# A change to a kernel

A Trainium2 kernel in Tile. Each change is traced through the code before it is run; then its result is given, and at the end why.

## The kernel

This version passes the check below.

~~~python
from contextlib import ExitStack
import concourse.bass as bass
import concourse.tile as tile
from concourse import mybir
from concourse.masks import make_identity
from concourse._compat import with_exitstack
F32 = mybir.dt.float32
F16 = mybir.dt.float16
BF16 = mybir.dt.bfloat16
F32R = mybir.dt.float32r
I32 = mybir.dt.int32
AF = mybir.ActivationFunctionType
OP = mybir.AluOpType
AX = mybir.AxisListType
P = 128
EPS = 1e-5
RSQRT_SEED = float(0x5F3759DF)
@with_exitstack
def gnn_kernel(
    ctx: ExitStack,
    tc: tile.TileContext,
    x: bass.AP,
    src: bass.AP,
    dst: bass.AP,
    cond: bass.AP,
    bn_w: bass.AP,
    bn_b: bass.AP,
    gcn_in_w: bass.AP,
    gcn_in_b: bass.AP,
    gcn_out_w: bass.AP,
    gcn_out_b: bass.AP,
    Wq: bass.AP,
    Wk: bass.AP,
    Wv: bass.AP,
    Wo: bass.AP,
    ln2_w: bass.AP,
    ln2_b: bass.AP,
    ln3_w: bass.AP,
    ln3_b: bass.AP,
    geglu_w: bass.AP,
    geglu_b: bass.AP,
    ffo_w: bass.AP,
    ffo_b: bass.AP,
    out: bass.AP,
):
    nc = tc.nc
    N, D = x.shape
    E = src.shape[0]
    BS, M, DC = cond.shape
    L = Wq.shape[0]
    DFF = ffo_w.shape[1]
    H = 8
    DH = D // H
    NB = N // P
    KC = D // P
    HP = H // 2
    ET = E // P
    NPG = N // BS
    NG = NB
    R = DFF // D
    MB = M // P
    assert (D, DC, DH, NPG) == (512, 512, 64, 64) and M == 256
    const = ctx.enter_context(tc.tile_pool(name="const", bufs=1))
    slots = ctx.enter_context(tc.tile_pool(name="slots", bufs=36))
    work = ctx.enter_context(tc.tile_pool(name="work", bufs=10))
    hpool = ctx.enter_context(tc.tile_pool(name="hpool", bufs=1))
    rows = ctx.enter_context(tc.tile_pool(name="rows", bufs=2))
    small = ctx.enter_context(tc.tile_pool(name="small", bufs=4))
    dram = ctx.enter_context(tc.tile_pool(name="dram", bufs=1, space=bass.MemoryType.DRAM))
    psum = ctx.enter_context(tc.tile_pool(name="psum", bufs=8, space=bass.MemoryType.PSUM))
    def bank(name):
        return psum.tile([P, 512], F32, tag="bank", name=name)
    def t512(name, dtype=F32):
        return work.tile([P, 512], dtype, tag="t512", name=name)
    def slot(name):
        return slots.tile([P, 2, 512], F32, tag="slot", name=name)
    def slots_of(n, name):
        return [slot(f"{name}_{i}") for i in range(n)]
    def load_w(w2d, name):
        w = slots_of(2, name)
        for i in range(2):
            load_w.last = nc.sync.dma_start(
                w[i], w2d[2 * i * P:2 * (i + 1) * P, :].rearrange("(k p) f -> p k f", p=P)
            )
        return w
    def load_row(vec, offset, name):
        t = rows.tile([P, D], F32, tag="row", name=name)
        nc.sync.dma_start(
            t, bass.AP(tensor=vec.tensor, offset=vec.offset + offset, ap=[[0, P], [1, D]])
        )
        return t
    def four(t):
        return t.rearrange("p (a b) -> p a b", a=4)
    def rsqrt(var, name, eps=0.0):
        k = var.shape[1]
        def t(n, dtype=F32):
            return small.tile([P, k], dtype, tag=f"rs_{n}{k}", name=f"{n}_{name}",
                              bufs=4 if k == 1 else 2)
        v = t("v")
        nc.vector.tensor_scalar(v, var, float(eps), None, OP.add)
        y = t("y")
        nc.vector.tensor_scalar(y.bitcast(I32), v.bitcast(I32), -0.5, RSQRT_SEED, OP.mult, OP.add)
        for i in range(3):
            a = t("a")
            nc.vector.scalar_tensor_tensor(a, y, -0.5, v, OP.mult, OP.mult)
            b = t("b")
            nc.vector.tensor_tensor(b, a, y, OP.mult)
            y2 = t("y")
            nc.vector.scalar_tensor_tensor(y2, b, 1.5, y, OP.add, OP.mult)
            y = y2
        return y
    def moments(xts, name, kept=None):
        n = len(xts)
        mv = kept
        if mv is None:
            mv = small.tile([P, 2 * n], F32, tag=f"mv{n}", name=f"mv_{name}", bufs=2)
        for i, xt in enumerate(xts):
            st = small.tile([P, 6], F32, tag="st", name=f"st_{name}_{i}")
            nc.vector.bn_stats(st, xt)
            nc.vector.bn_aggr(mv[:, 2 * i:2 * i + 2], st)
        return mv, rsqrt(mv.rearrange("p (n c) -> p n c", c=2)[:, :, 1], name, EPS)
    def scaled(xts, mv, rstd, name, to=None):
        xns = []
        for i, xt in enumerate(xts):
            xn = to[i] if to else t512(f"xn_{name}_{i}")
            nc.vector.tensor_scalar(xn, xt, mv[:, 2 * i:2 * i + 1], rstd[:, i:i + 1],
                                    OP.subtract, OP.mult)
            xns.append(xn)
        return xns
    def normalised(xts, name):
        return scaled(xts, *moments(xts, name), name)
    def transposed(t, name):
        pt = bank(f"tr_{name}")
        for k in range(4):
            transposed.last = nc.tensor.transpose(pt[:, k * P:(k + 1) * P],
                                                  t[:, k * P:(k + 1) * P], ident)
        return pt
    ident = const.tile([P, P], F32, name="ident")
    make_identity(nc, ident)
    ones = const.tile([P, 1], F32, name="ones")
    nc.vector.memset(ones, 1.0)
    cols = const.tile([P, 4 * L * KC + 2 * KC], F32, name="cols")
    gcols = const.tile([P, L * 2 * DFF // P], F32, name="gcols")
    dinv = const.tile([P, NB], F32, name="dinv")
    x_mean = const.tile([P, 2, NB], F32, name="x_mean")
    x_root = const.tile([P, NB], F32, name="x_root")
    c_dram = dram.tile([NB, P, N], F32, name="c_dram")
    left_dram = dram.tile([NB, P, N], F32, name="left_dram")
    LN2W, LN2B, LN3W, LN3B = (i * L * KC for i in range(4))
    BNW = 4 * L * KC
    BNB = BNW + KC
    hall = hpool.tile([P, NB, D], F32, name="hall")
    h = [hall[:, nb, :] for nb in range(NB)]
    cond_dram = dram.tile([NG, P, 7 * 512], F32, name="cond_dram")
    def sums_of_b(t, b11, b12, b21, b22, t1, t2, t4, t_last=None):
        t.tensor_tensor(t1, b12, b11, OP.subtract)
        t.tensor_tensor(b12, b22, b12, OP.subtract)
        t.tensor_tensor(t2, b22, t1, OP.subtract)
        (t_last or t).tensor_tensor(t4, b21, t2, OP.subtract)
    def sums_of_a(t, a11, a12, a21, a22, s1, s2, s4):
        t.tensor_tensor(s1, a21, a22, OP.add)
        t.tensor_tensor(a21, a11, a21, OP.subtract)
        t.tensor_tensor(s2, s1, a11, OP.subtract)
        t.tensor_tensor(s4, a12, s2, OP.subtract)
    def halves_of(t):
        return t.rearrange("p (a b) -> p a b", a=2)
    def cond_blocks(t):
        b = [halves_of(t[i][:, j, :]) for i in range(4) for j in range(2)]
        return [b[0], b[1], b[3], b[6], b[4], b[5], b[2]]
    def turn_cond(g, by=(0, 1)):
        t = slots_of(4, f"ct_0_{g}")
        tiles = raw_conds.pop(g)
        for i, ctile in enumerate(tiles):
            pt = transposed(ctile, f"cond_{g}_{i}")
            r0 = (i % MB) * P
            to = t[i // MB].rearrange("p a (b c) -> p a b c", b=2)[:, :, :, r0:r0 + P]
            of = pt.rearrange("p (a b c) -> p a b c", a=2, b=2)
            if by[i % 2]:
                nc.vector.tensor_copy(to, of)
            else:
                nc.scalar.copy(to, of)
        return t
    def sum_cond(g, t):
        b = [t[i][:, j, :] for i in range(4) for j in range(2)]
        sums_of_b(nc.gpsimd, b[0], b[2], b[1], b[3], b[4], b[5], b[6])
        unsaved.append((g, t))
    def prepare_cond(g):
        t = turn_cond(g)
        sum_cond(g, t)
        return cond_blocks(t)
    unsaved, raw_conds = [], {}
    def fetch_cond(g):
        if g < NG:
            raw_conds[g] = [t512(f"cond_{g}_{i}") for i in range(2 * MB)]
            for i, ctile in enumerate(raw_conds[g]):
                nc.sync.dma_start(
                    ctile, cond[2 * g + i // MB, (i % MB) * P:(i % MB + 1) * P, :]
                )
    def save_conds():
        while unsaved:
            g, t = unsaved.pop()
            for i in range(4):
                to = cond_dram[g][:, 1024 * i:min(1024 * (i + 1), 3584)]
                nc.sync.dma_start(to, t[i].rearrange("p a b -> p (a b)")[:, :to.shape[1]])
    def load_cond(l, g):
        t = slots_of(4, f"ct_{l}_{g}")
        for i in range(4):
            of = cond_dram[g][:, 1024 * i:min(1024 * (i + 1), 3584)]
            nc.sync.dma_start(t[i].rearrange("p a b -> p (a b)")[:, :of.shape[1]], of)
        return cond_blocks(t)
    def next_cond(l, g):
        if g < NG:
            conds[l, g] = load_cond(l, g) if l else prepare_cond(g)
    conds = {}
    def blocks_of_w(w):
        return [w[k][:, :, d * M:(d + 1) * M] for d in range(2) for k in range(2)]
    def multiply(to, left, right, cols_of, start):
        for n, (l0, l1, r0, r1) in enumerate(cols_of):
            at = to if len(cols_of) == 1 else to[:, n * (r1 - r0):(n + 1) * (r1 - r0)]
            for k in range(2):
                nc.tensor.matmul(at, left[:, k, l0:l1], right[:, k, r0:r1],
                                 start=start and n == 0 and k == 0,
                                 stop=n == len(cols_of) - 1 and k == 1, skip_group_check=True)
    def blocks_out(t):
        return [t[d][:, :, b * M:(b + 1) * M] for d in range(2) for b in range(2)]
    def of_k(w, right):
        return lambda i, to, start: multiply(
            to, w[i], right[i], [(c * P, (c + 1) * P, 0, M) for c in range(2)], start)
    def of_v(w, right):
        return lambda i, to, start: multiply(
            to, right[i], w[i], [(c * P, (c + 1) * P, 0, M) for c in range(2)], start)
    def begin(l, g, x, of, s1):
        t = slots_of(2, f"{x}_{l}_{g}")
        a = bank(f"pa_{x}_{l}_{g}")
        of(0, a, True)
        nc.scalar.copy(s1, a)
        yield t, s1
        of(1, a, False)
        nc.scalar.copy(blocks_out(t)[0], halves_of(a))
    graph = ExitStack()
    gp = graph.enter_context(tc.tile_pool(name="graph", bufs=1))
    edges_i = gp.tile([ET, 2, P], I32, name="edges_i")
    nc.sync.dma_start(edges_i[:, 0, :], src.rearrange("(t p) -> t p", p=P))
    nc.scalar.dma_start(edges_i[:, 1, :], dst.rearrange("(t p) -> t p", p=P))
    xs = slots_of(NB // 2, "x")
    xb = [xs[nb // 2][:, nb % 2, :] for nb in range(NB)]
    for nb in range(NB):
        (nc.scalar if nb % 2 else nc.sync).dma_start(xb[nb], x[nb * P:(nb + 1) * P, :])
    fetch_cond(0)
    raw_wk = load_w(Wk[0], "wk_0")
    w_in = load_w(gcn_in_w, "w_in")
    raw_wv = load_w(Wv[0], "wv_0")
    fetch_cond(1)
    ids_f = slot("ids_f").rearrange("p a b -> p (a b)")
    numbered = nc.gpsimd.iota(ids_f, pattern=[[1, N]], base=0, channel_multiplier=0,
                   allow_small_or_imprecise_dtypes=True)
    ids = gp.tile([P, N], F16, name="ids")
    tid = gp.tile([P, 1], I32, name="tid")
    nc.gpsimd.iota(tid, pattern=[[0, 1]], base=0, channel_multiplier=1)
    n_cols = cols.shape[1]
    prow = gp.tile([n_cols, P], F32, name="prow")
    at = 0
    for vec in (ln2_w, ln2_b, ln3_w, ln3_b):
        nc.gpsimd.dma_start(prow[at:at + L * KC, :], vec.rearrange("l (k p) -> (l k) p", p=P))
        at += L * KC
    for vec in (bn_w, bn_b):
        nc.gpsimd.dma_start(prow[at:at + KC, :], vec.rearrange("(k p) -> k p", p=P))
        at += KC
    grow = gp.tile([P, P], F32, name="grow")
    nc.gpsimd.dma_start(grow, geglu_b.rearrange("l (c p) -> (l c) p", p=P))
    WIN = 48
    AHEAD = (WIN - N // ET) // 2
    first_of = [min(max(t * (N // ET) - AHEAD, 0), N - WIN) for t in range(ET)]
    edges_f = gp.tile([ET, 3, P], F32, name="edges_f")
    nc.vector.tensor_copy(edges_f[:, 2, :], edges_i[:, 1, :])
    first = gp.tile([P, 2], F32, name="first")
    nc.vector.tensor_scalar(first[:, 0:1], tid, float(N // ET), float(-AHEAD), OP.mult, OP.add)
    nc.vector.tensor_scalar(first[:, 0:1], first[:, 0:1], 0.0, float(N - WIN), OP.max, OP.min)
    nc.vector.tensor_scalar(first[:, 1:2], first[:, 0:1], float(WIN), None, OP.add)
    part_i = gp.tile([ET, 2, P], I32, name="part_i")
    nc.vector.tensor_scalar(part_i[:, 0, :], edges_i[:, 0, :], P - 1, None, OP.bitwise_and)
    nc.vector.tensor_scalar(part_i[:, 1, :], edges_i[:, 0, :], 7, None, OP.logical_shift_right)
    high = gp.tile([ET, P], F32, name="high")
    nc.vector.tensor_copy(high, part_i[:, 1, :])
    nc.vector.tensor_copy(edges_f[:, 0, :], part_i[:, 0, :])
    nc.vector.scalar_tensor_tensor(edges_f[:, 1, :], high, float(WIN), edges_f[:, 2, :],
                                   OP.mult, OP.add)
    nc.vector.tensor_scalar(edges_f[:, 1, :], edges_f[:, 1, :], first[:, 0:1], None, OP.subtract)
    ends = gp.tile([P, 2], F32, name="ends")
    nc.vector.tensor_reduce(ends[:, 0:1], edges_f[:, 2, :], AX.X, OP.min)
    nc.vector.tensor_reduce(ends[:, 1:2], edges_f[:, 2, :], AX.X, OP.max)
    outside = gp.tile([P, 2], F32, name="outside")
    nc.vector.tensor_tensor(outside[:, 0:1], ends[:, 0:1], first[:, 0:1], OP.is_lt)
    outside_last = nc.vector.tensor_tensor(outside[:, 1:2], ends[:, 1:2], first[:, 1:2], OP.is_ge)
    pe = bank("edges")
    for i in range(2):
        nc.tensor.transpose(pe[:, i * P:(i + 1) * P], edges_f[:, i, :], ident)
    pout = bank("outside")
    nc.tensor.matmul(pout[:1, :2], ones, outside, start=True, stop=True)
    pc = bank("pc")
    nc.tensor.transpose(pc[:, :n_cols], prow, ident[:n_cols, :n_cols])
    pg = bank("pg")
    nc.tensor.transpose(pg[:, :P], grow, ident)
    edges_t = gp.tile([P, 2, ET], F32, name="edges_t")
    nc.scalar.copy(edges_t, pe[:, :2 * P].rearrange("p (a b) -> p a b", a=2))
    low_t, key_t = edges_t[:, 0, :], edges_t[:, 1, :]
    minus_low = gp.tile([P, ET], F32, name="minus_low")
    nc.scalar.mul(minus_low, pe[:, :P], -1.0)
    n_out = gp.tile([1, 2], F32, name="n_out")
    nc.vector.tensor_copy(n_out, pout[:1, :2])
    total_out = gp.tile([1, 1], I32, name="total_out")
    nc.vector.tensor_tensor(total_out, n_out[:, 0:1], n_out[:, 1:2], OP.add)
    nc.scalar.copy(cols, pc[:, :n_cols])
    nc.scalar.copy(gcols, pg[:, :P])
    ids_made = nc.scalar.copy(ids, ids_f)
    (_, load_act, load_pe, load_dve, _), (unsorted,) = nc.values_load_multi_w_load_instructions(total_out, min_val=0,
                                                                   max_val=2 * P)
    with tc.issue_after(load_pe.ins), tc.issue_after(load_act.ins):
        turned = [turn_cond(0, (0, 0))]
    cond_turned = transposed.last
    h0T = [slots_of(2, f"h0T{i}") for i in range(2)]
    with tc.issue_after(outside_last.ins):
        mean, root = moments(xb, "x", x_mean.rearrange("p a b -> p (a b)"))
    with tc.issue_after(numbered.ins):
        nc.gpsimd.tensor_copy(x_root, root)
    for nb, xn in enumerate(scaled(xb, mean, root, "x", xb)):
        with tc.issue_after(cond_turned.ins):
            pt = transposed(xn, f"x{nb}")
        c0 = (nb % 4) * P
        for k in range(2):
            with tc.issue_after(ids_made.ins):
                nc.scalar.activation(h0T[nb // 4][k][:, :, c0:c0 + P],
                                     four(pt)[:, 2 * k:2 * k + 2, :], AF.Relu)
    bmv = small.tile([P, KC, 2], F32, tag="bmv", name="bmv", bufs=1)
    bst = small.tile([P, KC, 2, 6], F32, tag="bst", name="bst", bufs=1)
    for i in range(2):
        for k in range(KC):
            nc.vector.bn_stats(bst[:, k, i, :], h0T[i][k // 2][:, k % 2, :])
    for k in range(KC):
        nc.vector.bn_aggr(bmv[:, k, :], bst[:, k, :, :].rearrange("p a b -> p (a b)"))
    brs = rsqrt(bmv[:, :, 1], "bn", EPS)
    bscale, bmean, bshift = (small.tile([P, KC], F32, tag=f"{n}", name=f"{n}", bufs=1)
                             for n in ("bscale", "bmean", "bshift"))
    nc.vector.tensor_tensor(bscale, brs, cols[:, BNW:BNW + KC], OP.mult)
    nc.vector.tensor_tensor(bmean, bmv[:, :, 0], bscale, OP.mult)
    nc.vector.tensor_tensor(bshift, cols[:, BNB:BNB + KC], bmean, OP.subtract)
    for i in range(2):
        for k in range(KC):
            hk = h0T[i][k // 2][:, k % 2, :]
            if k % 2:
                scaled_last = nc.vector.tensor_scalar(hk, hk, bscale[:, k:k + 1],
                                                      bshift[:, k:k + 1], OP.mult, OP.add)
            else:
                shifted_last = nc.scalar.activation(hk, hk, AF.Identity, bias=bshift[:, k:k + 1],
                                                    scale=bscale[:, k:k + 1])
    def project_steps(nb, hT, w, name, emit):
        ph = bank(f"hw_{name}_{nb}")
        c0 = (nb % 4) * P
        for k in range(KC):
            nc.tensor.matmul(ph, hT[nb // 4][k // 2][:, k % 2, c0:c0 + P],
                             w[k // 2][:, k % 2, :], start=(k == 0), stop=(k == KC - 1),
                             skip_group_check=True)
            yield
        emit(nb, ph)
    def project_block(*args):
        for _ in project_steps(*args):
            pass
    def rows_of(name):
        pairs = slots_of(NB // 2, name)
        return [pairs[nb // 2][:, nb % 2, :] for nb in range(NB)]
    def by_sources(t):
        return t.rearrange("p a (s n) -> p (a s) n", n=P)
    C = slots_of(NB, "c")
    counts = [by_sources(c.bitcast(F32R)) for c in C]
    ident_16 = gp.tile([P, P], BF16, name="ident_16")
    nc.gpsimd.tensor_copy(ident_16, ident)
    sums = slot("sums")
    sums_t = sums.rearrange("p a b -> p (a b)")
    pdeg = bank("deg")
    HALF = P // 2
    def degrees(d, of, part):
        nc.vector.tensor_tensor(part, of[:, 0, :], of[:, 1, :], OP.add)
        nc.vector.tensor_tensor(part[:, :2 * P], part[:, :2 * P], part[:, 2 * P:], OP.add)
        of_d = sums_t[:, d * P:(d + 1) * P]
        nc.vector.tensor_tensor(of_d, part[:, :P], part[:, P:2 * P], OP.add)
        nc.tensor.matmul(pdeg[:, d:d + 1], of_d, ones, start=True, stop=True,
                         skip_group_check=True)
    def low_hot(t, name):
        hot = gp.tile([P, P], BF16, tag="low", name=name, bufs=5)
        nc.vector.tensor_scalar(hot, ids[:, :P], low_t[:, t:t + 1], None, OP.is_equal)
        return hot
    def low_hots(t, n):
        off = gp.tile([P, n, P], BF16, tag="off", name=f"off_{t}", bufs=2)
        for i in range(n):
            nc.scalar.activation(off[:, i, :], ids[:, :P], AF.Abs, bias=minus_low[:, t + i:t + i + 1])
        nc.scalar.activation(off, off, AF.Relu, bias=1.0, scale=-1.0)
        return [off[:, i, :] for i in range(n)]
    acc, counted, lows = {}, {}, {}
    def touched(t):
        f = first_of[t]
        return range(f // HALF, (f + WIN - 1) // HALF + 1)
    def count(t):
        if t % 8 == 0:
            lows.update(zip(range(t + 4, t + 8), low_hots(t + 4, 4)))
        low = lows.pop(t) if t in lows else low_hot(t, f"lo_{t}")
        hot = gp.tile([P, NB, WIN], BF16, tag="hot", name=f"hot_{t}", bufs=10)
        nc.vector.tensor_scalar(hot.rearrange("p s n -> p (s n)"), ids[:, :NB * WIN],
                                key_t[:, t:t + 1], None, OP.is_equal)
        for j in touched(t):
            begun = j in acc
            if not begun:
                acc[j] = bank(f"cs_{j}")
            done = t + 1 == ET or j not in touched(t + 1)
            n0, n1 = max(first_of[t], j * HALF), min(first_of[t] + WIN, (j + 1) * HALF)
            to = acc[j].rearrange("p (s n) -> p s n", n=HALF)
            if done:
                nc.tensor.matmul(to[:, j // 2, :], ident_16,
                                 ident_16[:, j % 2 * HALF:(j % 2 + 1) * HALF],
                                 start=False, stop=False, skip_group_check=True)
            nc.tensor.matmul(to[:, :, n0 - j * HALF:n1 - j * HALF],
                             low, hot[:, :, n0 - first_of[t]:n1 - first_of[t]],
                             start=not begun, stop=done, skip_group_check=True)
            if done:
                nc.scalar.copy(counts[j // 2][:, :, j % 2 * HALF:(j % 2 + 1) * HALF], to)
                counted[j] = t
        for j, when in list(counted.items()):
            if t - when >= 8:
                if j % 2:
                    degrees(j // 2, C[j // 2], t512(f"part_{j // 2}"))
                del counted[j]
    def count_any():
        pe = bank("edges_any")
        for i, of in enumerate((edges_f[:, 2, :], high)):
            nc.tensor.transpose(pe[:, i * P:(i + 1) * P], of, ident)
        both = hall[:, 0, :2 * ET].rearrange("p (a t) -> p a t", a=2)
        nc.vector.tensor_copy(both, pe[:, :2 * P].rearrange("p (a b) -> p a b", a=2))
        masks = by_sources(hall[:, 1:3, :])
        for s in range(NB):
            nc.vector.tensor_scalar(masks[:, s, :], both[:, 1, :], float(s), None, OP.is_equal)
        for quarter in range(4):
            of = [bank(f"ca_{quarter}_{s}") for s in range(4)]
            n0 = quarter * 2 * P
            for t in range(ET):
                low = low_hot(t, f"la_{quarter}_{t}")
                for s in range(NB):
                    hot = gp.tile([P, 2 * P], BF16, tag="hot", name=f"ha_{quarter}_{t}_{s}",
                                  bufs=10)
                    nc.vector.tensor_scalar(hot, ids[:, n0:n0 + 2 * P], both[:, 0, t:t + 1],
                                            masks[:, s, t:t + 1], OP.is_equal, OP.mult)
                    c0 = s % 2 * 2 * P
                    nc.tensor.matmul(of[s // 2][:, c0:c0 + 2 * P], low, hot,
                                     start=(t == 0 and s % 2 == 0),
                                     stop=(t == ET - 1 and s % 2 == 1), skip_group_check=True)
            for q in range(2):
                d = 2 * quarter + q
                c0 = (d % 2 * 2 + q) * P
                nc.tensor.matmul(of[d // 2][:, c0:c0 + P], ident_16, ident_16,
                                 start=False, stop=True, skip_group_check=True)
            whole = [hall[:, 3:5, :], hall[:, 5:7, :]]
            for s in range(4):
                for i in range(2):
                    for q in range(2):
                        nc.scalar.copy(by_sources(whole[q])[:, 2 * s + i, :],
                                       of[s][:, (2 * i + q) * P:(2 * i + q + 1) * P])
            for q in range(2):
                d = 2 * quarter + q
                degrees(d, whole[q], hall[:, 7, :])
                nc.scalar.copy(C[d].bitcast(F32R), whole[q])
                nc.vector.tensor_tensor(whole[q], whole[q], C[d], OP.subtract)
                nc.sync.dma_start(left_dram[d].rearrange("p (a b) -> p a b", a=2), whole[q])
        root = rsqrt(pdeg[:, :NB], "deg_any")
        begin_h()
        add_left(sums, [hs_in], h, root, "in")
    def begin_h():
        nc.sync.dma_start(hall, bass.AP(tensor=gcn_in_b.tensor, offset=gcn_in_b.offset,
                                        ap=[[0, P], [0, NB], [1, D]]))
    def add_left(left, parts, to, root, name):
        for d in range(NB):
            nc.sync.dma_start(left.rearrange("p a b -> p (a b)"), left_dram[d])
            pl = bank(f"left_{name}_{d}")
            for s in range(NB):
                of = by_sources(left)[:, s, :]
                if len(parts) == 1:
                    nc.vector.tensor_scalar(of, of, root[:, s:s + 1], None, OP.mult)
                for i, part in enumerate(parts):
                    nc.tensor.matmul(pl, of, part[s], start=(s == 0 and i == 0),
                                     stop=(s == NB - 1 and i == len(parts) - 1))
            nc.vector.scalar_tensor_tensor(to[d], pl, root[:, d:d + 1], to[d], OP.mult, OP.add)
    begin_h()
    hs_in = rows_of("hs_in")
    steps = (step for nb in range(NB)
             for step in project_steps(nb, h0T, w_in, "in",
                                       lambda nb, ph: nc.scalar.copy(hs_in[nb], ph)))
    firsts = slot("firsts")
    conds[0, 0] = cond_blocks(turned[0])
    begun = list(begin(0, 0, "kT", of_k(blocks_of_w(raw_wk), conds[0, 0]), firsts[:, 0, :]))
    first_values = begin(0, 0, "v", of_v(blocks_of_w(raw_wv), conds[0, 0]), firsts[:, 1, :])
    turned.append(turn_cond(1, (0, 0)))
    conds[0, 1] = cond_blocks(turned[1])
    with ExitStack() as behind:
        for begun_by in (scaled_last, shifted_last):
            behind.enter_context(tc.issue_after(begun_by.ins))
        for t in range(ET):
            if t % (ET // (NB * KC)) == 0:
                next(steps)
            count(t)
        for _ in steps:
            pass
        begun.append(next(first_values))
        with tc.issue_after(load_dve.ins):
            for j in counted:
                if j % 2:
                    degrees(j // 2, C[j // 2], t512(f"part_{j // 2}"))
    with tc.If(unsorted > 0):
        count_any()
    root = rsqrt(pdeg[:, :NB], "deg")
    for _ in first_values:
        pass
    def of_twelve_bits(rows):
        return [t.bitcast(F32R) for t in rows]
    def aggregate(parts, name, emit):
        for ds in [(0, 1), *((d,) for d in range(2, NB))]:
            pa = [bank(f"agg_{name}_{d}") for d in ds]
            for s in range(NB):
                for d, to in zip(ds, pa):
                    for i, part in enumerate(parts):
                        nc.tensor.matmul(to, counts[d][:, s, :], part[s],
                                         start=(s == 0 and i == 0),
                                         stop=(s == NB - 1 and i == 1))
            for d, to in zip(ds, pa):
                emit(d, to)
    graph.close()
    parts_pool = graph.enter_context(tc.tile_pool(name="parts", bufs=NB))
    high_rows = [parts_pool.tile([P, 512], F32, tag="high", name=f"high_{nb}") for nb in range(NB)]
    parts_in = of_twelve_bits(high_rows), of_twelve_bits(rows_of("hs_low"))
    for nb in range(NB):
        own, hi = hs_in[nb], high_rows[nb]
        if nb == NB - 1:
            nc.scalar.mul(own, own, root[:, nb:nb + 1])
            nc.scalar.copy(parts_in[0][nb], own)
            last_low = nc.gpsimd.tensor_tensor(parts_in[1][nb], own, hi, OP.subtract)
        else:
            nc.scalar.mul(parts_in[0][nb], own, root[:, nb:nb + 1])
            nc.vector.scalar_tensor_tensor(parts_in[1][nb], own, root[:, nb:nb + 1], hi,
                                           OP.mult, OP.subtract)
    nc.gpsimd.tensor_copy(dinv, root)
    with tc.issue_after(last_low.ins):
        sum_cond(0, turned[0])
    def into_h(d, pa):
        nc.vector.scalar_tensor_tensor(h[d], pa, root[:, d:d + 1], h[d], OP.mult, OP.add)
    def acc_tile(name):
        return accs.tile([P, 512], F32, tag="acc", name=name)
    def norm(blocks, name):
        return dict(zip(blocks, normalised([h[nb] for nb in blocks], name)))
    def turn(xn, to_halves, c0, wcol, bcol, name, by=(0, 1)):
        pt = transposed(xn, name)
        for k in range(KC):
            to = to_halves[k // 2][:, k % 2, c0:c0 + P]
            of = pt[:, k * P:(k + 1) * P]
            w, b = cols[:, wcol + k:wcol + k + 1], cols[:, bcol + k:bcol + k + 1]
            if by[k % 2]:
                nc.vector.tensor_scalar(to, of, w, b, OP.mult, OP.add)
            else:
                nc.scalar.activation(to, of, AF.Identity, bias=b, scale=w)
    def weight_sums(w, name):
        s = slots_of(2, name)
        blk = blocks_of_w(w)
        s1, s2, s4 = (halves_of(s[i // 2][:, i % 2, :]) for i in range(3))
        sums_of_a(nc.gpsimd, *blk, s1, s2, s4)
        return [blk[0], blk[1], s4, blk[3], s1, s2, blk[2]]
    def seven(name, product, c11, c12, c21, c22, s1=None):
        b, c, d = (bank(f"{n}_{name}") for n in ("pb", "pc", "pd"))
        begun = s1 is not None
        if not begun:
            a = bank(f"pa_{name}")
            product(0, a, True)
            s1 = acc_tile(f"s1_{name}")
            nc.scalar.copy(s1, a)
        product(5, b, True)
        u2 = acc_tile(f"u2_{name}")
        nc.vector.tensor_tensor(u2, b, s1, OP.add)
        product(6, c, True)
        u3 = acc_tile(f"u3_{name}")
        nc.vector.tensor_tensor(u3, c, u2, OP.add)
        product(4, d, True)
        nc.vector.tensor_tensor(c22, halves_of(d), halves_of(u3), OP.add)
        if not begun:
            product(1, a, False)
            nc.scalar.copy(c11, halves_of(a))
        product(3, c, False)
        nc.vector.tensor_tensor(c21, halves_of(c), halves_of(u2), OP.add)
        product(2, d, False)
        return nc.vector.tensor_tensor(c12, halves_of(d), halves_of(u2), OP.add)
    def keys(l, g, wk, begun=None):
        kT, s1 = begun or (slots_of(2, f"kT_{l}_{g}"), None)
        return kT, seven(f"k_{l}_{g}", of_k(wk, conds[l, g]), *blocks_out(kT), s1)
    def values(l, g, wv, begun=None):
        v, s1 = begun or (slots_of(2, f"v_{l}_{g}"), None)
        v11, v21, v12, v22 = blocks_out(v)
        seven(f"v_{l}_{g}", of_v(wv, conds.pop((l, g))), v11, v12, v21, v22, s1)
        return v
    def kv(l, g, wk, wv, between=lambda: None):
        kT, _ = keys(l, g, wk)
        between()
        return kT, values(l, g, wv)
    def scores(l, g, qT, kT):
        c0 = (g % 4) * P
        probs = []
        banks = [bank(f"sc_{l}_{g}_{u}") for u in range(4)]
        for c2 in range(2):
            for a in range(2):
                for j in range(2):
                    pj = slice(j * DH, (j + 1) * DH)
                    for b in range(2):
                        nc.tensor.matmul(
                            banks[2 * c2 + j][b * NPG:(b + 1) * NPG, a * M:(a + 1) * M],
                            qT[g // 4][c2][pj, a, c0 + b * NPG:c0 + (b + 1) * NPG],
                            kT[c2][pj, a, b * M:(b + 1) * M], start=True, stop=True)
        for u in range(4):
            ps3 = banks[u].rearrange("p (a m) -> p a m", a=2)
            nmax = small.tile([P, 2], F32, tag="nmax", name=f"nmax_{l}_{g}_{u}")
            nc.vector.tensor_reduce(nmax, ps3, AX.X, OP.max, negate=True)
            pr = t512(f"pr_{l}_{g}_{u}")
            pr3 = pr.rearrange("p (a m) -> p a m", a=2)
            tot = small.tile([P, 2], F32, tag="tot", name=f"tot_{l}_{g}_{u}")
            for a in range(2):
                nc.scalar.activation(pr3[:, a, :], ps3[:, a, :], AF.Exp,
                                     bias=nmax[:, a:a + 1], accum_out=tot[:, a:a + 1])
            inv = small.tile([P, 2], F32, tag="inv", name=f"inv_{l}_{g}_{u}")
            nc.vector.reciprocal(inv, tot)
            for a in range(2):
                nc.vector.tensor_scalar(pr3[:, a, :], pr3[:, a, :], inv[:, a:a + 1], None, OP.mult)
            probs.append(pr)
        return probs
    def mix(l, g, probs, v, between=lambda: None):
        oT = t512(f"oT_{l}_{g}")
        po = bank(f"po_{l}_{g}")
        def weigh(c2, pTs):
            for a in range(2):
                c = 2 * c2 + a
                for b in range(2):
                    for m in range(MB):
                        for j in range(2):
                            n0 = c * P + b * NPG
                            at = (a * MB + m) * P + b * NPG
                            nc.tensor.matmul(
                                po[j * DH:(j + 1) * DH, n0:n0 + NPG],
                                v[b][:, m, c * P + j * DH:c * P + (j + 1) * DH],
                                pTs[j][:, at:at + NPG],
                                start=(m == 0), stop=(m == MB - 1))
        last = None
        for c2 in range(2):
            pTs = []
            for j in range(2):
                u = 2 * c2 + j
                pt = transposed(probs[u], f"pr_{l}_{g}_{u}")
                pT = t512(f"pT_{l}_{g}_{u}")
                if j:
                    nc.vector.tensor_copy(pT, pt)
                else:
                    nc.scalar.copy(pT, pt)
                pTs.append(pT)
            if last is not None:
                between()
                weigh(*last)
            last = (c2, pTs)
        weigh(*last)
        nc.vector.tensor_copy(oT, po)
        return oT
    def attn_out(l, g, oT, wo):
        pw = bank(f"pw_{l}_{g}")
        for c in range(HP):
            nc.tensor.matmul(pw, oT[:, c * P:(c + 1) * P], wo[c // 2][:, c % 2, :],
                             start=(c == 0), stop=(c == HP - 1))
        nc.vector.tensor_tensor(h[g], pw, h[g], OP.add)
    def order7(blk, s1, s2, s4):
        return [blk[0], blk[1], s4, blk[3], s1, s2, blk[2]]
    def load_geglu(l, r):
        return [load_w(geglu_w[l][:, r * D:(r + 1) * D], f"wval_{l}_{r}"),
                load_w(geglu_w[l][:, DFF + r * D:DFF + (r + 1) * D], f"wgate_{l}_{r}")]
    def load_out(l, r):
        return load_w(ffo_w[l][r * D:(r + 1) * D, :], f"wff_{l}_{r}")
    def geglu_weights(l, r, wval, wgate):
        s = slots_of(3, f"ges_{l}_{r}")
        sums_of_a(nc.gpsimd, *wval, *wgate, *s)
        return order7([*wval, *wgate], *s)
    def out_weights(t, l, r, wff):
        s = slots_of(2, f"wffs_{l}_{r}")
        b11, b12, b21, b22 = (wff[k][:, :, d * M:(d + 1) * M] for k in range(2) for d in range(2))
        t1, t2, t4 = (halves_of(s[i // 2][:, i % 2, :]) for i in range(3))
        sums_of_b(t, b11, b12, b21, b22, t1, t2, t4)
        return [b11, b21, b22, t4, t1, t2, b12]
    class Quad:
        def __init__(self, l, r, c, left, right, fT):
            self.n, self.c, self.fT = f"{l}_{r}_{c}", c, fT
            self.cv = l * 2 * DFF // P + r * KC + c
            self.left, self.right = left, right
        def product(self, i, to, start):
            multiply(to, self.left[i], self.right[i],
                     [(self.c * P, (self.c + 1) * P, 0, 512)], start)
        def first(self):
            self.a = bank(f"ga_{self.n}")
            self.product(0, self.a, True)
            self.s1 = acc_tile(f"gs1_{self.n}")
            nc.scalar.copy(self.s1, self.a)
        def second(self):
            self.product(1, self.a, False)
        def gate(self, pre, name):
            cg = self.cv + DFF // P
            nc.scalar.activation(pre, pre, AF.Gelu, bias=gcols[:, cg:cg + 1])
        def rest(self):
            n, c, bias = self.n, self.c, gcols[:, self.cv:self.cv + 1]
            pb, pc, pd = (bank(f"{x}_{n}") for x in ("gb", "gc", "gd"))
            self.product(5, pb, True)
            u2 = acc_tile(f"gu2_{n}")
            nc.vector.tensor_tensor(u2, pb, self.s1, OP.add)
            self.product(6, pc, True)
            u3 = acc_tile(f"gu3_{n}")
            nc.vector.tensor_tensor(u3, pc, u2, OP.add)
            self.product(4, pd, True)
            g1 = t512(f"g1_{n}")
            nc.vector.tensor_tensor(g1, pd, u3, OP.add)
            self.gate(g1, n)
            self.product(3, pc, False)
            g0 = t512(f"g0_{n}")
            nc.vector.tensor_tensor(g0, pc, u2, OP.add)
            self.gate(g0, n)
            self.product(2, pd, False)
            v1 = acc_tile(f"gv1_{n}")
            nc.vector.scalar_tensor_tensor(v1, pd, bias, u2, OP.add, OP.add)
            f0, f1 = (self.fT[i][c // 2][:, c % 2, :] for i in range(2))
            nc.vector.tensor_tensor(f1, v1, g1, OP.mult)
            return lambda: nc.vector.scalar_tensor_tensor(f0, self.a, bias, g0, OP.add, OP.mult)
    def quads_of(l, r, left, right):
        fT = [slots_of(2, f"fT_{l}_{r}_{i}") for i in range(2)]
        return fT, slots_of(3, f"fs_{l}_{r}"), [Quad(l, r, c, left, right, fT) for c in range(KC)]
    def geglu(quads, fT, s, begun, beside=lambda c: None):
        for c, q in enumerate(quads):
            if not begun:
                q.first()
            last = q.rest()
            if not begun:
                q.second()
            last()
            k = c % 2
            beside(c)
            a11, a12, a21, a22 = (fT[i][j][:, k, :] for i in range(2) for j in range(2))
            s1, s2, s4 = (x[:, k, :] for x in s)
            if c < 2:
                nc.vector.tensor_tensor(a21, a11, a21, OP.subtract)
            else:
                nc.vector.tensor_tensor(s2, a22, a21, OP.subtract)
                nc.vector.tensor_tensor(s1, s2, a11, OP.add)
                nc.vector.tensor_tensor(s4, a12, s2, OP.subtract)
        return order7([*fT[0], *fT[1]], *s)
    def ffn_out(l, r, s, left, right, last):
        n = f"{l}_{r}_{s}"
        t = nc.vector if last else nc.gpsimd
        a, b, c, d = (bank(f"{x}_{n}") for x in ("fa", "fb", "fc", "fd"))
        h11, h12, h21, h22 = (hall[:, 4 * i + 2 * s:4 * i + 2 * s + 2, j * M:(j + 1) * M]
                              for i in range(2) for j in range(2))
        def product(i, to, start):
            multiply(to, left[i], right[i],
                     [((2 * s + q) * P, (2 * s + q + 1) * P, 0, M) for q in range(2)], start)
        product(0, a, True)
        s1 = acc_tile(f"fs1_{n}")
        nc.scalar.copy(s1, a)
        product(6, c, True)
        s7 = acc_tile(f"fs7_{n}")
        nc.scalar.copy(s7, c)
        product(4, d, True)
        nc.vector.tensor_tensor(h22, halves_of(d), h22, OP.add)
        product(5, b, True)
        u2 = acc_tile(f"fu2_{n}")
        nc.vector.tensor_tensor(u2, b, s1, OP.add)
        t.tensor_tensor(h21, halves_of(u2), h21, OP.add)
        t.tensor_tensor(h12, halves_of(u2), h12, OP.add)
        t.tensor_tensor(s7, s7, u2, OP.add)
        t.tensor_tensor(h22, halves_of(s7), h22, OP.add)
        product(1, a, False)
        nc.vector.tensor_tensor(h11, halves_of(a), h11, OP.add)
        product(3, c, False)
        nc.vector.tensor_tensor(h21, halves_of(c), h21, OP.add)
        product(2, d, False)
        nc.vector.tensor_tensor(h12, halves_of(d), h12, OP.add)
    xns = {}
    def into_h_and_norm(d, pa):
        into_h(d, pa)
        if d in (1, 3):
            ready_first(0, [d - 1, d])
    def ready_first(l, blocks):
        for i in range(0, len(blocks), 2):
            pair = blocks[i:i + 2]
            xns.update({nb: h[nb] for nb in pair} if l == L else norm(pair, f"ln2_{l}_{pair[0]}"))
    def turn_first(l, blocks):
        for nb in blocks:
            xn, c0 = xns.pop(nb), nb % 4 * P
            if l < L:
                turn(xn, lnT[nb // 4], c0, LN2W + l * KC, LN2B + l * KC, f"ln2_{l}_{nb}")
            else:
                pt = transposed(xn, f"hT_{nb}")
                for k in range(2):
                    nc.scalar.copy(lnT[nb // 4][k][:, :, c0:c0 + P],
                                   four(pt)[:, 2 * k:2 * k + 2, :])
    lnT = [slots_of(2, f"ln2T_0_{i}") for i in range(2)]
    aggregate(parts_in, "in", into_h_and_norm)
    graph.close()
    accs = ctx.enter_context(tc.tile_pool(name="accs", bufs=6))
    def load_rest(l):
        return (load_w(Wq[l], f"wq_{l}"), load_w(Wo[l], f"wo_{l}"),
                load_row(ffo_b, l * D, f"ffb_{l}"))
    def load_projections(l):
        wk, wv = load_w(Wk[l], f"wk_{l}"), load_w(Wv[l], f"wv_{l}")
        wk, wv = weight_sums(wk, f"wks_{l}"), weight_sums(wv, f"wvs_{l}")
        next_cond(l, 0)
        return (wk, wv, *load_rest(l))
    def load_last():
        w = load_w(gcn_out_w, "w_out")
        bias = load_row(gcn_out_b, 0, "bias_out")
        again = slots_of(NB, "ce")
        for d in range(NB):
            counts[d] = by_sources(again[d].bitcast(F32R))
            nc.gpsimd.dma_start(again[d].bitcast(F32R).rearrange("p a b -> p (a b)"), c_dram[d])
        return w, bias
    projections = (weight_sums(raw_wk, "wks_0"), weight_sums(raw_wv, "wvs_0"), *load_rest(0))
    sum_cond(1, turned[1])
    with tc.issue_after(load_w.last.ins):
        for d in range(NB):
            nc.sync.dma_start(c_dram[d], C[d].rearrange("p a b -> p (a b)"))
    for l in range(L):
        wk, wv, wq, wo, ffb = projections
        if l:
            kv_next = kv(l, 0, wk, wv, lambda: ready_first(l, left_to_turn[2:]))
            turn_first(l, left_to_turn)
            next_cond(l, 1)
        else:
            kT, last_key = keys(0, 0, wk, begun[0])
            with tc.issue_after(last_key.ins):
                ready_first(0, [4, 5])
                turn_first(0, [0, 1, 2, 3])
                kv_next = kT, values(0, 0, wv, begun[1])
                ready_first(0, [6, 7])
            turn_first(0, [4, 5])
            kT_1, _ = keys(0, 1, wk)
            turn_first(0, [6, 7])
        qT = []
        for i in range(2):
            qt = slots_of(2, f"qT_{l}_{i}")
            for c in range(HP):
                pq = bank(f"pq_{l}_{i}_{c}")
                for k in range(KC):
                    nc.tensor.matmul(pq, wq[k // 2][:, k % 2, c * P:(c + 1) * P],
                                     lnT[i][k // 2][:, k % 2, :],
                                     start=(k == 0), stop=(k == KC - 1))
                nc.scalar.mul(qt[c // 2][:, c % 2, :], pq, DH ** -0.5)
            qT.append(qt)
        ln3T = [slots_of(2, f"ln3T_{l}_{i}") for i in range(2)]
        ln3S = slots_of(3, f"ln3S_{l}")
        right = [ln3T[0][0], ln3T[0][1], ln3T[1][1], ln3S[2], ln3S[0], ln3S[1], ln3T[1][0]]
        def ln3_norm(nb):
            ln3_scale(nb, moments([h[nb]], f"ln3_{l}_{nb}"))
        def ln3_bias(nb, t=nc.gpsimd):
            t.tensor_tensor(h[nb], h[nb], ffb, OP.add)
        def ln3_scale(nb, of, biased=True):
            xns[nb], = scaled([h[nb]], *of, f"ln3_{l}_{nb}")
            if biased:
                ln3_bias(nb)
        def ln3_turn(nb, by=(0, 1)):
            turn(xns.pop(nb), ln3T[nb // 4], nb % 4 * P, LN3W + l * KC, LN3B + l * KC,
                 f"ln3_{l}_{nb}", by)
        def ln3_sums(t, nb):
            c0 = nb % 4 * P
            of = [ln3T[i][k][:, :, c0:c0 + P] for k in range(2) for i in range(2)]
            sums_of_b(t, *of, *(x[:, :, c0:c0 + P] for x in ln3S), nc.gpsimd)
        oT = None
        for g in range(NG - 1):
            kT, v = kv_next
            if g == NG - 2:
                raw = load_geglu(l, 0)
            if l == 0:
                fetch_cond(g + 2)
            probs = scores(l, g, qT, kT)
            if g:
                attn_out(l, g - 1, oT, wo)
            if g == NG - 2:
                kv_next = kv(l, g + 1, wk, wv, lambda: ln3_norm(g - 1))
                left = geglu_weights(l, 0, *raw)
            elif g:
                of = moments([h[g - 1]], f"ln3_{l}_{g - 1}")
                kv_next = kv(l, g + 1, wk, wv, lambda: ln3_scale(g - 1, of))
            elif l:
                kv_next = kv(l, 1, wk, wv)
            else:
                kv_next = kT_1, values(0, 1, wv)
            save_conds()
            next_cond(l, g + 2)
            if g:
                ln3_turn(g - 1)
                if g - 1 >= 4:
                    ln3_sums(nc.gpsimd, g - 1)
            oT = mix(l, g, probs, v)
        g = NG - 1
        kT, v = kv_next
        fT, fS, quads = quads_of(l, 0, left, right)
        probs = scores(l, g, qT, kT)
        attn_out(l, g - 1, oT, wo)
        quads[0].first()
        quads[1].first()
        oT = mix(l, g, probs, v, quads[2].first)
        ln3_norm(g - 1)
        attn_out(l, g, oT, wo)
        ln3_scale(g, moments([h[g]], f"ln3_{l}_{g}"), False)
        quads[3].first()
        quads[0].second()
        ln3_turn(g - 1, (0, 0))
        ln3_sums(nc.vector, g - 1)
        quads[1].second()
        ln3_turn(g, (1, 1))
        ln3_sums(nc.vector, g)
        ln3_bias(g, nc.vector)
        quads[2].second()
        quads[3].second()
        last = l == L - 1
        lnT = None
        base, fetched = [], {}
        def fetch_x(nb):
            fetched[nb] = t512(f"x_again_{nb}")
            nc.sync.dma_start(fetched[nb], x[nb * P:(nb + 1) * P, :])
        def base_of(nb):
            if nb + 1 < NB:
                fetch_x(nb + 1)
            xt = fetched.pop(nb)
            mean = x_mean[:, nb // 4, nb % 4 * 2:nb % 4 * 2 + 2]
            xn, = scaled([xt], mean, x_root[:, nb:nb + 1], f"again_{nb}")
            nc.vector.scalar_tensor_tensor(base[nb], xn, 0.0, xt, OP.max, OP.add)
        for r in range(R):
            if r:
                wff = out_weights(nc.gpsimd, l, r, raw_out)
            else:
                raw_out = load_out(l, 0)
            if r + 1 < R:
                raw = load_geglu(l, r + 1)
            if r:
                fT, fS, quads = quads_of(l, r, left, right)
                beside = lambda c: None
                if last and r >= R - 2:
                    beside = lambda c: base_of(4 * (r - R + 2) + c)
            else:
                if last:
                    base.extend(rows_of("base"))
                    fetch_x(0)
                wff = []
                beside = lambda c: wff.extend(
                    out_weights(nc.vector, l, 0, raw_out) if c == 2 else [])
            fT = geglu(quads, fT, fS, not r, beside)
            if r + 1 < R:
                raw_out = load_out(l, r + 1)
                left = geglu_weights(l, r + 1, *raw)
                for s in range(2):
                    ffn_out(l, r, s, fT, wff, False)
            else:
                lnT = [slots_of(2, f"ln2T_{l + 1}_{i}") for i in range(2)]
                if last:
                    w_out, bias_out = load_last()
                else:
                    projections = load_projections(l + 1)
                ffn_out(l, r, 0, fT, wff, True)
                ready_first(l + 1, [0, 1, 4, 5])
                ffn_out(l, r, 1, fT, wff, True)
                turn_first(l + 1, [0, 1, 4, 5])
                left_to_turn = [2, 3, 6, 7]
                ready_first(l + 1, left_to_turn[:2])
    ready_first(L, left_to_turn[2:])
    turn_first(L, left_to_turn)
    for nb in range(NB):
        nc.gpsimd.tensor_tensor(base[nb], base[nb], bias_out, OP.add)
    hs_out = [rows_of("hs_high_out"), rows_of("hs_low_out")]
    parts_out = [of_twelve_bits(rows) for rows in hs_out]
    def into_parts(nb, ph):
        nc.scalar.mul(parts_out[0][nb], ph, dinv[:, nb:nb + 1])
        nc.vector.scalar_tensor_tensor(parts_out[1][nb], ph, dinv[:, nb:nb + 1],
                                       hs_out[0][nb], OP.mult, OP.subtract)
    def into_out(d, pa):
        ot = t512(f"ot_{d}")
        nc.vector.scalar_tensor_tensor(ot, pa, dinv[:, d:d + 1], base[d], OP.mult, OP.add)
        nc.sync.dma_start(out[d * P:(d + 1) * P, :], ot)
    for nb in range(NB):
        project_block(nb, lnT, w_out, "out", into_parts)
    with tc.If(unsorted > 0):
        add_left(slot("left_out"), hs_out, base, dinv, "out")
    aggregate(parts_out, "out", into_out)
_INS = [
    "x", "src", "dst", "L0_gnn_cond", "L0_gnn_bn_w", "L0_gnn_bn_b",
    "L0_gnn_gcn_in_w", "L0_gnn_gcn_in_b", "L0_gnn_gcn_out_w", "L0_gnn_gcn_out_b",
    "L0_gnn_Wq", "L0_gnn_Wk", "L0_gnn_Wv", "L0_gnn_Wo",
    "L0_gnn_ln2_w", "L0_gnn_ln2_b", "L0_gnn_ln3_w", "L0_gnn_ln3_b",
    "L0_gnn_geglu_w", "L0_gnn_geglu_b", "L0_gnn_ffo_w", "L0_gnn_ffo_b",
]
def kernel(**inputs):
    import numpy as _np
    import concourse.bacc as _bacc
    import concourse.tile as _tile
    from concourse import mybir as _mybir
    from concourse.bass_utils import run_bass_kernel_spmd as _run
    nc = _bacc.Bacc("TRN2", target_bir_lowering=False, num_devices=1)
    arrays, args = {}, []
    for name in _INS:
        a = _np.ascontiguousarray(inputs[name])
        arrays[f"in_{name}_dram"] = a
        args.append(
            nc.dram_tensor(
                f"in_{name}_dram", a.shape, _mybir.dt.from_np(a.dtype), kind="ExternalInput"
            ).ap()
        )
    shape = tuple(inputs["x"].shape)
    args.append(
        nc.dram_tensor("out_0_dram", shape, _mybir.dt.float32, kind="ExternalOutput").ap()
    )
    with _tile.TileContext(nc) as tc:
        gnn_kernel(tc, *args)
    r = _run(nc, [arrays], core_ids=[0])
    return r.results[0]["out_0_dram"]
~~~

## The check

Each version is built for the chip and then run in the instruction-level simulator with its race detector on. The run must end, and the outputs must be finite and agree with the reference within bounds. A version can fail by a data race, a semaphore race, a deadlock, NaN or inf, wrong values, a read of memory that it has not written, or a refusal by the build. The simulator fills memory that was never written with NaN and refuses most reads of bytes that still belong to an earlier tile. Tile gives a tile its slot at its first write; tiles of one tag take their slots in the order in which the code first writes them, while other ready work may be reordered; a deadlock over slots is found when the kernel is built.

## Change 1, to the kernel above

~~~diff
--- before.py
+++ after.py
@@ -1,4 +1,4 @@
-from contextlib import ExitStack
+from contextlib import ExitStack, contextmanager
 import concourse.bass as bass
 import concourse.tile as tile
 from concourse import mybir
@@ -68,6 +68,15 @@
     small = ctx.enter_context(tc.tile_pool(name="small", bufs=4))
     dram = ctx.enter_context(tc.tile_pool(name="dram", bufs=1, space=bass.MemoryType.DRAM))
     psum = ctx.enter_context(tc.tile_pool(name="psum", bufs=8, space=bass.MemoryType.PSUM))
+    @contextmanager
+    def waiting_for(ins, engine):
+        traced = nc.cur_bb.bb.instructions
+        n = len(traced)
+        yield
+        for i in traced[n:]:
+            if i.engine == engine:
+                tc.add_manual_dep(i, ins.ins.name, mybir.DependencyInfo(
+                    mybir.DependencyClass.Sync, mybir.DependencyReason.DATA))
     def bank(name):
         return psum.tile([P, 512], F32, tag="bank", name=name)
     def t512(name, dtype=F32):
@@ -97,7 +106,7 @@
             return small.tile([P, k], dtype, tag=f"rs_{n}{k}", name=f"{n}_{name}",
                               bufs=4 if k == 1 else 2)
         v = t("v")
-        nc.vector.tensor_scalar(v, var, float(eps), None, OP.add)
+        rsqrt.first = nc.vector.tensor_scalar(v, var, float(eps), None, OP.add)
         y = t("y")
         nc.vector.tensor_scalar(y.bitcast(I32), v.bitcast(I32), -0.5, RSQRT_SEED, OP.mult, OP.add)
         for i in range(3):
@@ -234,9 +243,9 @@
         a = bank(f"pa_{x}_{l}_{g}")
         of(0, a, True)
         nc.scalar.copy(s1, a)
-        yield t, s1
         of(1, a, False)
         nc.scalar.copy(blocks_out(t)[0], halves_of(a))
+        return t, s1
     graph = ExitStack()
     gp = graph.enter_context(tc.tile_pool(name="graph", bufs=1))
     edges_i = gp.tile([ET, 2, P], I32, name="edges_i")
@@ -248,9 +257,9 @@
         (nc.scalar if nb % 2 else nc.sync).dma_start(xb[nb], x[nb * P:(nb + 1) * P, :])
     fetch_cond(0)
     raw_wk = load_w(Wk[0], "wk_0")
+    fetch_cond(1)
     w_in = load_w(gcn_in_w, "w_in")
     raw_wv = load_w(Wv[0], "wv_0")
-    fetch_cond(1)
     ids_f = slot("ids_f").rearrange("p a b -> p (a b)")
     numbered = nc.gpsimd.iota(ids_f, pattern=[[1, N]], base=0, channel_multiplier=0,
                    allow_small_or_imprecise_dtypes=True)
@@ -493,8 +502,7 @@
                                        lambda nb, ph: nc.scalar.copy(hs_in[nb], ph)))
     firsts = slot("firsts")
     conds[0, 0] = cond_blocks(turned[0])
-    begun = list(begin(0, 0, "kT", of_k(blocks_of_w(raw_wk), conds[0, 0]), firsts[:, 0, :]))
-    first_values = begin(0, 0, "v", of_v(blocks_of_w(raw_wv), conds[0, 0]), firsts[:, 1, :])
+    begun = {"k0": begin(0, 0, "kT", of_k(blocks_of_w(raw_wk), conds[0, 0]), firsts[:, 0, :])}
     turned.append(turn_cond(1, (0, 0)))
     conds[0, 1] = cond_blocks(turned[1])
     with ExitStack() as behind:
@@ -506,7 +514,7 @@
             count(t)
         for _ in steps:
             pass
-        begun.append(next(first_values))
+        begun["v0"] = begin(0, 0, "v", of_v(blocks_of_w(raw_wv), conds[0, 0]), firsts[:, 1, :])
         with tc.issue_after(load_dve.ins):
             for j in counted:
                 if j % 2:
@@ -514,8 +522,9 @@
     with tc.If(unsorted > 0):
         count_any()
     root = rsqrt(pdeg[:, :NB], "deg")
-    for _ in first_values:
-        pass
+    with waiting_for(rsqrt.first, mybir.EngineType.PE):
+        begun["k1"] = begin(0, 1, "kT", of_k(blocks_of_w(raw_wk), conds[0, 1]),
+                            slot("firsts_1")[:, 0, :])
     def of_twelve_bits(rows):
         return [t.bitcast(F32R) for t in rows]
     def aggregate(parts, name, emit):
@@ -834,14 +843,14 @@
             turn_first(l, left_to_turn)
             next_cond(l, 1)
         else:
-            kT, last_key = keys(0, 0, wk, begun[0])
+            kT, last_key = keys(0, 0, wk, begun["k0"])
             with tc.issue_after(last_key.ins):
                 ready_first(0, [4, 5])
                 turn_first(0, [0, 1, 2, 3])
-                kv_next = kT, values(0, 0, wv, begun[1])
+                kv_next = kT, values(0, 0, wv, begun["v0"])
                 ready_first(0, [6, 7])
             turn_first(0, [4, 5])
-            kT_1, _ = keys(0, 1, wk)
+            kT_1, _ = keys(0, 1, wk, begun["k1"])
             turn_first(0, [6, 7])
         qT = []
         for i in range(2):
~~~

### Trace

1. The hunks in order.
- Import of `contextmanager`.
- New `waiting_for(ins, engine)`: adds a Sync/DATA edge to `ins` from each instruction the block traces on `engine`.
- `rsqrt.first` records the first vector instruction of each `rsqrt`.
- `begin` stops being a generator: products 0 and 1 and both copies are traced at once, and it returns `(t, s1)`. Touches tags `slot` and `bank`.
- `fetch_cond(1)` moves ahead of `w_in` and `raw_wv` on the sync queue; tag `t512`.
- `begun` becomes a dict with `"k0"`; `first_values` goes.
- `"v0"` is traced whole before the `tc.If`.
- After `root`, a new `begin` for keys of group 1: slots `kT_0_1_0/1`, `firsts_1`, one bank.
- `keys`/`values` take `begun["k0"]`, `["v0"]`, `["k1"]`.

2. Shapes. `x` is [1024, 512] given `xs = slots_of(NB // 2)` and `h0T` in two groups of four blocks: NB = 8, NG = 8, KC = 4, MB = 2. A slot is [128, 2, 512] fp32, 4 KiB per partition, with `bufs=36`. No pool changes size, so no space sum is needed; what changes is the number of live tiles.

3. `begin` for k0. Before, `list(begin(...))` ran the whole generator and gave `[(t, s1)]`. Now the same instructions come in the same order and the same pair is returned. This hunk is equivalent.

4. `begin` for v0. Product 1 and the copy into `blocks_out(t)[0]` now precede the `If`. They read `w[1]` and `right[1]` = `b[1]` of `turned[0]`, written by `turn_cond(0)`. `values` takes `v11` = `blocks_out(v)[0]`, the same view. Effects: bank `pa_v_0_0` is released before the `If`, and slot `v_0_0_0` is written before it.

5. Does k1 read raw operands? `of_k(blocks_of_w(raw_wk), conds[0, 1])` uses i = 0, 1: `blk[0]`, `blk[1]`, and `cond_blocks` entries `b[0]`, `b[1]`, both in `turned[1][0]`, written by `turn_cond(1, (0, 0))`.
- `sums_of_a` overwrites only `a21` = `blk[2]`.
- `sum_cond` passes `b[0], b[2], b[1], b[3]` as b11, b12, b21, b22, and `sums_of_b` overwrites `b12` = `b[2]` and writes `b[4..6]`.
- `weight_sums` returns `blk[0], blk[1]` first.
So products 0 and 1 equal those `seven` would have formed. With `s1` given, `seven` skips them and writes c22, c21, c12; c11 comes from `begin`. The values hold.

6. Accumulation in `pa_kT_0_1`. `multiply` has two column groups; `start` holds only at n = 0, k = 0. The Trainium skill, "PSUM — Partial Sum Buffer", states that the first flag clears the written-bits over the whole bank, and that a later matmul overwrites where the bit is clear. So n = 1, k = 0 overwrites columns 256..511 and k = 1 adds. Product 1 has `start=False` and adds after the copy to `s1`. `firsts_1[:, 0, :]` is written by `nc.scalar.copy(s1, a)` before `u2 = b + s1`; half 1 is never read.

7. The new edge. `rsqrt.first` at that point is the `"deg"` call, which overwrote the `"deg_any"` value. It reads `pdeg` and sits after the `If` in the same block as the eight PE matmuls of k1. It depends on no k1 instruction, so the edge alone closes no cycle. How `add_manual_dep` treats these raw instruction objects is not printed; the verdict does not rest on it.

8. `fetch_cond(1)` earlier. Tag `t512` has 10 buffers; `cond_0_*` and `cond_1_*` take 8, as before, and no other `t512` write lies between the old and new position. Only the queue order differs.

9. Banks after the `If`: `pdeg` until `rsqrt.first`, `pa_kT_0_1`, then two `agg_in` banks. That is far below 8. In `count_any`: `pdeg`, `edges_any`, four `ca`, and one `left`, now without `pa_v`.

10. Slot count at the `If`. `xs`, `ids_f`, `h0T` and `w_in` have had their last readers. Live: `raw_wk` 2, `raw_wv` 2, `turned[0]` 4, `turned[1]` 4, `C` 8, `sums` 1, `hs_in` 4, `firsts` 1, `kT_0_0` 2, `v_0_0` 2, which is 30 counting every named tile. By first write, `kT_0_0_1` and `v_0_0_1` are not yet written, because `blocks_out(t)[0]` lies in `t[0]`; that gives 28. During the count loop, `h0T` 4 and `w_in` 2 add to this: 34 at most with `v_0_0_0`, one more than before and within 36.

11. After the `If`. `sums` is last used inside it: 27. The new writes are `firsts_1` and `kT_0_1_0`: 29. `hs_low` takes 4: 33. `hs_in` pair i is released after blocks 2i and 2i+1 are split, so all four go: 29.

12. During `aggregate(parts_in)`. `lnT` and `turn_first` write nothing yet; `ready_first` uses `t512`. `C` stays live until the DMAs to `c_dram`, which are issued behind `load_w.last`, the last `wo` load. Code order of first writes: `wks_0` 2, `wvs_0` 2, `wq` 2, `wo` 2, then `sum_cond(1)` writes `turned[1][2]` and `[3]`.

13. Correction to step 10. `turn_cond` writes only `t[i // MB]` = `t[0]`, `t[1]`; `t[2]`, `t[3]` are first written in `sum_cond`. So each `turned` holds 2 at the `If`: 24, then 23, 25 after k1, 29 with `hs_low`, 25 without `hs_in`. `sum_cond(0)` adds 2: 27. The eight projection slots give 35 even while `hs_low` is live, so `wo` gets its slots and the `c_dram` DMAs can issue. `sum_cond(1)` needs 37 with `hs_low`, or 33 once the aggregate ends, and the aggregate needs no new slot. At worst GpSimd stalls there; `nc.gpsimd.tensor_copy(dinv, root)` and `last_low` precede it.

14. Is there a later peak while `C` is held? The `c_dram` DMAs need only `C` and the `wo` load, so they free 8 without any further slot: 25. Then `kT_0_0_1`, `lnT[0]` 2, `v_0_0_1`, `lnT[1]` 2, `kT_0_1_1` give 32, with `firsts` and `firsts_1` released as `u2` reads them. From `keys(0, 1)` on, the live set matches the old one. No wait for a slot depends on a later holder.

15. Is the order of first writes at odds with the PE edge? `firsts_1` and `kT_0_1_0` are written before `hs_low`, so `hs_low` follows k1's copies on ScalarE. Those wait for the matmuls, which wait for `rsqrt.first`, which needs only `pdeg`. The chain runs forward, with free slots at 25.

16. Weighing. No step found a certain fault. The riskiest new access is k1's early read of `raw_wk` and `turned[1][0]`, closed by the in-place writes touching only `a21` and `b12`, both traced later. Slot pressure rises by two and peaks at 35 before the release of `C`. The remaining doubt lies in how the builder takes the manual edge. The forecast is a pass.

Verdict before the run: it passes the check (chance of passing: 77 in 100).

### Result

The version passed the check.

## Why change 1 passed

A near version deadlocked:

~~~text
DeadlockException: Deadlock detected!
Tile ffb_2_22269 (needed by I-22270, InstDMACopy from kernel.py::97) is waiting for a slot of tag 'row' of pool 'rows' (bufs=2); all of that tag's slots are held by ffb_0_15249, ffb_1_18780.
Tile edges_any_1303 (needed by I-1302, BassTileConditionalBlock from kernel.py::523) is waiting for a slot of tag 'bank' of pool 'psum' (bufs=8); only 2 of that tag's slots are held (by deg_412, pa_v_0_0_1291), but this control-flow block can't start until as many are free as its body uses.
If the tiles on a line above must be live at the same time, raise bufs= for their tag or give some of them another tag.
  line 1029, in kernel: with _tile.TileContext(nc) as tc:
~~~

From that version to this one:

~~~diff
--- before.py
+++ after.py
@@ -244,7 +244,7 @@
         of(0, a, True)
         nc.scalar.copy(s1, a)
-        yield t, s1
         of(1, a, False)
         nc.scalar.copy(blocks_out(t)[0], halves_of(a))
+        return t, s1
     graph = ExitStack()
     gp = graph.enter_context(tc.tile_pool(name="graph", bufs=1))
@@ -503,6 +503,5 @@
     firsts = slot("firsts")
     conds[0, 0] = cond_blocks(turned[0])
-    begun = list(begin(0, 0, "kT", of_k(blocks_of_w(raw_wk), conds[0, 0]), firsts[:, 0, :]))
-    first_values = begin(0, 0, "v", of_v(blocks_of_w(raw_wv), conds[0, 0]), firsts[:, 1, :])
+    begun = {"k0": begin(0, 0, "kT", of_k(blocks_of_w(raw_wk), conds[0, 0]), firsts[:, 0, :])}
     turned.append(turn_cond(1, (0, 0)))
     conds[0, 1] = cond_blocks(turned[1])
@@ -516,5 +515,5 @@
         for _ in steps:
             pass
-        begun.append(next(first_values))
+        begun["v0"] = begin(0, 0, "v", of_v(blocks_of_w(raw_wv), conds[0, 0]), firsts[:, 1, :])
         with tc.issue_after(load_dve.ins):
             for j in counted:
@@ -525,6 +524,6 @@
     root = rsqrt(pdeg[:, :NB], "deg")
     with waiting_for(rsqrt.first, mybir.EngineType.PE):
-        for _ in first_values:
-            pass
+        begun["k1"] = begin(0, 1, "kT", of_k(blocks_of_w(raw_wk), conds[0, 1]),
+                            slot("firsts_1")[:, 0, :])
     def of_twelve_bits(rows):
         return [t.bitcast(F32R) for t in rows]
@@ -845,12 +844,12 @@
             next_cond(l, 1)
         else:
-            kT, last_key = keys(0, 0, wk, begun[0])
+            kT, last_key = keys(0, 0, wk, begun["k0"])
             with tc.issue_after(last_key.ins):
                 ready_first(0, [4, 5])
                 turn_first(0, [0, 1, 2, 3])
-                kv_next = kT, values(0, 0, wv, begun[1])
+                kv_next = kT, values(0, 0, wv, begun["v0"])
                 ready_first(0, [6, 7])
             turn_first(0, [4, 5])
-            kT_1, _ = keys(0, 1, wk)
+            kT_1, _ = keys(0, 1, wk, begun["k1"])
             turn_first(0, [6, 7])
         qT = []
~~~

The weak place is tag `bank` at `tc.If(unsorted > 0)`. The rule comes from the message: the block cannot start until as many banks are free as its body uses.

In the near version `next(first_values)` stops at `yield t, s1`, so `pa_v_0_0` stays held until `of(1, a, False)` and its copy. Those matmuls sit under `waiting_for(rsqrt.first, ...)`. That instruction reads `pdeg`, which `degrees` writes inside the block. The block waits for the bank, the bank for `rsqrt.first`, and `rsqrt.first` for the block. The message names `deg_412` and `pa_v_0_0_1291` as holders: six of 8 are free, which is too few. The `ffb_2_22269` line is likely a consequence.

Here `begun["v0"] = begin(...)` runs whole before the block, so only `pdeg` must stay held and seven banks can be free. The body therefore likely needs seven. The edge now holds back only the eight matmuls of `begun["k1"]`, whose bank is first written after the block and blocks nothing ahead of it.

The original kernel also left `first_values` half done across the block, but without the edge; the second product could likely be scheduled ahead of the block and free the bank. A run on the chip: not run.

The trace in hindsight. The outcome was reached largely by other reasons: step 16 ranked the early read of `raw_wk` riskiest, while the tight place was `bank` at the `If`. Step 4 held the deciding fact, `pa_v_0_0` "released before the `If`", but as a side effect.

Step 9 is false: "`edges_any`, four `ca`, and one `left`" makes six for the body, yet six free banks were refused; the need is likely seven.

Step 16's "peaks at 35" is low: `sum_cond(1)` can take a 36th slot for `turned[1][2]` while `C` and `hs_low` are live.

Step 2 inferred unprinted shapes. Step 7 left `add_manual_dep` open; the pass shows the build accepts the edge, and the near deadlock likely shows it binds.

To carry over. When a manual wait is added to instructions traced after a `tc.If`, list the tiles those instructions keep held across the block, and check whether the awaited instruction depends on the block. Count the block's need as slots that must be free at entry, which here exceeded step 9's hand count of six, made of tiles live at the same time.
